# A change to a kernel

A Trainium2 kernel in Tile for eight cores. Each change is traced through the code before it is run; then its result is given, and at the end why.

## The inputs

From the reference program:

~~~python
kernel_name = 'mk_seq_postln_d1_jaxref_r8_8682ca'
_drawn_inputs = setup_float32
def setup_float32(seed: int=0):
    np.random.seed(seed)
    _w = jnp.asarray
    def _L0_attn_setup():
        import jax, jax.numpy as jnp
        import numpy as np
        import math
        B, T, E = (1, 256, 128)
        H = 16
        D = E // H
        L = 64
        key = jax.random.key(0)
        ks = jax.random.split(key, 7)
        s = lambda fan: 1.0 / math.sqrt(fan)
        return {'hidden_states': jax.random.normal(ks[0], (B, T, E), dtype=jnp.float32), 'Wq': jax.random.normal(ks[1], (E, E), dtype=jnp.float32) * s(E), 'Wk_down': jax.random.normal(ks[2], (L, E), dtype=jnp.float32) * s(E), 'Wv_down': jax.random.normal(ks[3], (L, E), dtype=jnp.float32) * s(E), 'q_to_latent': jax.random.normal(ks[4], (H, D, L), dtype=jnp.float32) * s(D), 'v_up': jax.random.normal(ks[5], (H, L, D), dtype=jnp.float32) * s(L), 'Wout': jax.random.normal(ks[6], (E, E), dtype=jnp.float32) * s(E)}
    _L0_attn_in = _L0_attn_setup()
    def _L0_ffn_setup():
        import jax, jax.numpy as jnp
        import numpy as np
        B, S, D = (4, 256, 128)
        E, H, TOP_K = (8, 256, 2)
        key = jax.random.key(0)
        k_x, k_g, k_w1, k_w2, k_w3 = jax.random.split(key, 5)
        s_d = 1.0 / np.sqrt(D)
        s_h = 1.0 / np.sqrt(H)
        return {'x': jax.random.normal(k_x, (B, S, D), dtype=jnp.float32), 'w_gate': jax.random.normal(k_g, (D, E), dtype=jnp.float32) * s_d, 'w1': jax.random.normal(k_w1, (E, D, H), dtype=jnp.float32) * s_d, 'w3': jax.random.normal(k_w3, (E, D, H), dtype=jnp.float32) * s_d, 'w2': jax.random.normal(k_w2, (E, H, D), dtype=jnp.float32) * s_h}
    _L0_ffn_in = _L0_ffn_setup()
    _d = {'L0_attn_hidden_states': _L0_attn_in['hidden_states'], 'L0_attn_Wq': _L0_attn_in['Wq'], 'L0_attn_Wk_down': _L0_attn_in['Wk_down'], 'L0_attn_Wv_down': _L0_attn_in['Wv_down'], 'L0_attn_q_to_latent': _L0_attn_in['q_to_latent'], 'L0_attn_v_up': _L0_attn_in['v_up'], 'L0_attn_Wout': _L0_attn_in['Wout'], 'L0_ffn_w_gate': _L0_ffn_in['w_gate'], 'L0_ffn_w1': _L0_ffn_in['w1'], 'L0_ffn_w3': _L0_ffn_in['w3'], 'L0_ffn_w2': _L0_ffn_in['w2']}
    _x0 = _d['L0_attn_hidden_states']
    _d['L0_attn_hidden_states'] = jax.random.normal(jax.random.fold_in(jax.random.key(0), 1), (16, 512, 128), dtype=_x0.dtype)
    del _x0
    return _d
def setup_float32(seed=0):
    import zlib
    import numpy as np
    out = dict(_drawn_inputs(seed))
    spreads = {}
    factors = {}
    for name, (base, spread) in spreads.items():
        noise = np.random.default_rng([zlib.crc32(name.encode()), seed]).standard_normal(out[name].shape)
        drawn = base * np.exp(spread * noise) if base else spread * noise
        out[name] = jnp.asarray(drawn.astype(out[name].dtype))
    for name, factor in factors.items():
        out[name] = (out[name] * factor).astype(out[name].dtype)
    return out
def setup_inputs():
    return {k: jnp.asarray(v).astype(jnp.bfloat16) for k, v in setup_float32(0).items()}
~~~

## The kernel

This version passes the check below.

~~~python
import concourse.bass as bass
import concourse.tile as tile
from concourse import mybir
BF = mybir.dt.bfloat16
F32 = mybir.dt.float32
ACT = mybir.ActivationFunctionType
ALU = mybir.AluOpType
GROUPS = [list(range(8))]
NB = 2
T = 512
H = 16
NE = 8
def input_shard_spec():
    return {"L0_attn_hidden_states": (("core_a", "core_b", "hbm"), None, None)}
def kernel(tc, ins, outs):
    nc = tc.nc
    hs = ins["L0_attn_hidden_states"]
    out = outs[0]
    with (
        tc.sbuf_pool(name="const", bufs=1) as cp,
        tc.sbuf_pool(name="work", bufs=3) as wp,
        tc.psum_pool(name="acc", bufs=1) as ap,
    ):
        warm = cp.tile([128, 512], BF, name="warm")
        nc.vector.memset(warm[:], 0.0)
        wact = cp.tile([128, 1], F32, name="wact")
        nc.scalar.activation(wact[:], warm[:, 0:1], ACT.Exp)
        identb = cp.tile([128, 128], BF, name="identb")
        nc.gpsimd.memset(identb[:], 1.0)
        nc.gpsimd.affine_select(identb[:], identb[:], pattern=[[-1, 128]], compare_op=ALU.is_equal, fill=0.0, base=0, channel_multiplier=1)
        q2l = cp.tile([128, 64], BF, name="q2l")
        nc.sync.dma_start(out=q2l[:], in_=ins["L0_attn_q_to_latent"].rearrange("h d l -> (h d) l"))
        x = [cp.tile([128, 4, 128], BF, name=f"x{b}") for b in range(NB)]
        nc.sync.dma_start(out=x[0][:].rearrange("p (f j) e -> p f j e", f=2), in_=hs[0].rearrange("(f p j) e -> p f j e", f=2, j=2))
        wkd = cp.tile([64, 128], BF, name="wkd")
        nc.sync.dma_start(out=wkd[:], in_=ins["L0_attn_Wk_down"][:, :])
        wq = cp.tile([128, 128], BF, name="wq")
        nc.sync.dma_start(out=wq[:], in_=ins["L0_attn_Wq"][:, :])
        wvd = cp.tile([64, 128], BF, name="wvd")
        nc.sync.dma_start(out=wvd[:], in_=ins["L0_attn_Wv_down"][:, :])
        vup = cp.tile([64, 16, 8], BF, name="vup")
        nc.sync.dma_start(out=vup[:], in_=ins["L0_attn_v_up"].rearrange("h l d -> l h d"))
        nc.sync.dma_start(out=x[1][:].rearrange("p (f j) e -> p f j e", f=2), in_=hs[1].rearrange("(f p j) e -> p f j e", f=2, j=2))
        wout = cp.tile([128, 128], BF, name="wout")
        nc.sync.dma_start(out=wout[:], in_=ins["L0_attn_Wout"][:, :])
        wgb = cp.tile([128, 8], BF, name="wgb")
        nc.sync.dma_start(out=wgb[:], in_=ins["L0_ffn_w_gate"][:, :])
        w1 = cp.tile([128, NE, 256], BF, name="w1")
        nc.sync.dma_start(out=w1[:], in_=ins["L0_ffn_w1"].rearrange("e d h -> d e h"))
        w3 = cp.tile([128, NE, 256], BF, name="w3")
        nc.sync.dma_start(out=w3[:], in_=ins["L0_ffn_w3"].rearrange("e d h -> d e h"))
        w2 = cp.tile([128, NE, 2, 128], BF, name="w2")
        nc.sync.dma_start(out=w2[:], in_=ins["L0_ffn_w2"].rearrange("e (c p) d -> p e c d", p=128))
        hm = cp.tile([128, 16], F32, name="hm")
        nc.gpsimd.memset(hm[:], 1.0)
        nc.gpsimd.affine_select(hm[:], hm[:], pattern=[[-8, 16]], compare_op=ALU.is_ge, fill=0.0, base=0, channel_multiplier=1)
        nc.gpsimd.affine_select(hm[:], hm[:], pattern=[[8, 16]], compare_op=ALU.is_ge, fill=0.0, base=7, channel_multiplier=-1)
        tri = cp.tile([128, 64], BF, name="tri")
        nc.gpsimd.memset(tri[:], 1.0)
        for o in (0, 64):
            nc.gpsimd.affine_select(tri[o : o + 64, :], tri[o : o + 64, :], pattern=[[1, 64]], compare_op=ALU.is_ge, fill=0.0, base=0, channel_multiplier=-1)
        vd = [cp.tile([128, 8, 8, 18], BF, name=f"vd{b}") for b in range(NB)]
        pz = [cp.tile([128, 2, 2, 2, 64], BF, name=f"pz{i}") for i in range(6)]
        xd = [cp.tile([128, 8, 2, 64], BF, name=f"xd{b}") for b in range(NB)]
        def fill_v(b):
            nc.gpsimd.memset(vd[b][:], 0.0)
            nc.gpsimd.memset(vd[b][0:64, :, :, 8:9], 1.0)
            nc.gpsimd.memset(vd[b][64:128, :, :, 17:18], 1.0)
        for t in pz:
            nc.gpsimd.memset(t[:, :, :, 0, :], 0.0)
        fill_v(0)
        km = [cp.tile([128, 8, 8, 2, 64], BF, name=f"km{b}") for b in range(NB)]
        wvT = cp.tile([128, 128], BF, name="wvT")
        wkT = cp.tile([128, 128], BF, name="wkT")
        wqT = cp.tile([128, 128], BF, name="wqT")
        woutT = cp.tile([128, 128], BF, name="woutT")
        wgh = cp.tile([128, 8], BF, name="wgh")
        wgl = cp.tile([128, 8], BF, name="wgl")
        ncs = cp.tile([128, 8], F32, name="ncs")
        onesq = cp.tile([128, 128], BF, name="onesq")
        q2lT = cp.tile([64, 128], BF, name="q2lT")
        xT = [cp.tile([128, T], BF, name=f"xT{b}") for b in range(NB)]
        qT = [cp.tile([128, T], BF, name=f"qT{b}") for b in range(NB)]
        kT = [cp.tile([128, T], BF, name=f"kT{b}") for b in range(NB)]
        pvt = [cp.tile([128, 4, 128], BF, name=f"pvt{b}") for b in range(NB)]
        x1 = [cp.tile([128, 4, 128], F32, name=f"x1{b}") for b in range(NB)]
        x1T = [cp.tile([128, T], BF, name=f"x1T{b}") for b in range(NB)]
        xg = [cp.tile([128, NE, T], BF, name=f"xg{b}") for b in range(NB)]
        gTs = [[cp.tile([128, 256], BF, name=f"gT{b}{f}") for f in range(2)] for b in range(NB)]
        expbase = cp.tile([128, 2], F32, name="expbase")
        rsall = cp.tile([128, 2, 2, 2, 16], F32, name="rsall")
        okt = cp.tile([128, 128], BF, name="okt")
        okc = cp.tile([128, 1], BF, name="okc")
        oki = cp.tile([1, 1], mybir.dt.int32, name="oki")
        ones = cp.tile([128, 1], BF, name="ones")
        eps = cp.tile([128, 1], F32, name="eps")
        neghalf = cp.tile([128, 2], F32, name="neghalf")
        identf = cp.tile([128, 128], F32, name="identf")
        iota8 = cp.tile([128, 8], F32, name="iota8")
        pools = {}
        def bank(tag="misc"):
            return ap.tile([128, 512], F32, name=tag)
        def big():
            return pools["big"].tile([128, 1024], F32, name="big")
        def tpose(dst, src, copy, ps):
            r, c = src.shape[0], src.shape[1]
            psb = ps[:].bitcast(BF)
            nc.tensor.transpose(psb[0:c, 0:r], src, identb[0:r, 0:r])
            copy(dst, psb[0:c, 0:r])
        def transpose_x(b, ps):
            psb = ps[:].bitcast(BF)
            for n in range(4):
                nc.tensor.transpose(psb[:, n * 128 : (n + 1) * 128], x[b][:, n, :], identb[:])
            return xT[b][:].rearrange("c (f p j) -> c f p j", f=2, j=2), psb[:, 0:512].rearrange("c (f j p) -> c f p j", f=2, j=2)
        def dup_x(b):
            nc.gpsimd.tensor_copy(xd[b][:], xT[b][:].rearrange("p (m s) -> p m s", m=8).unsqueeze(2).to_broadcast([128, 8, 2, 64]))
        def v_mm(b, half, tag):
            ps = bank(tag)
            for m in range(4):
                nc.tensor.matmul(ps[:, m * 128 : (m + 1) * 128], lhsT=xd[b][:, half * 4 + m, :, :].rearrange("p a s -> p (a s)"), rhs=wvT[:], start=True, stop=True)
            return ps[:].rearrange("p (m q a d) -> p m q a d", m=4, q=8, a=2)
        def v_evac(b, half, src):
            m = slice(half * 4, half * 4 + 4)
            nc.vector.tensor_copy(vd[b][0:64, m, :, 0:8], src[0:64, :, :, 0, :])
            nc.vector.tensor_copy(vd[b][64:128, m, :, 9:17], src[64:128, :, :, 1, :])
        def mask_k(b, q):
            for k in range(2):
                nc.vector.tensor_scalar(km[b][:, q, :, k, :], kT[b][:].rearrange("p (m s) -> p m s", m=8), hm[:, 2 * q + k : 2 * q + k + 1], None, op0=ALU.mult)
        def score(dst, b, q, m, t0, t1):
            nc.tensor.matmul(dst, lhsT=km[b][:, q, m, :, :].rearrange("p k s -> p (k s)"), rhs=qT[b][:, t0:t1], start=True, stop=True)
        def mask(dst, src):
            shape = list(src.shape)
            m = tri[:].unsqueeze(1)
            if len(shape) == 4:
                m = m.unsqueeze(1)
            nc.vector.tensor_tensor(dst, src, m.to_broadcast(shape), op=ALU.mult)
        slot = [0]
        normed = set()
        pvq = []
        late = []
        zn = [0]
        class Part:
            def __init__(self, b, f, held=False):
                self.b, self.f, self.acc = b, f, None
                self.held = [] if held else None
            def release(self):
                pvq.extend(self.held)
                self.held = None
            def mm(self, n, q, m, l):
                first = self.acc is None
                if first:
                    self.acc = bank("pv")
                o = self.acc[:, n * 144 + q * 18 : n * 144 + q * 18 + 18]
                nc.tensor.matmul(o, lhsT=l, rhs=vd[self.b][:, m, q, :], start=first, stop=True, skip_group_check=True)
            def normalise(self):
                rs = rsall[:, self.b, self.f, :, :]
                a4 = self.acc[:, 0:288].rearrange("p (n h d) -> p n h d", n=2, h=16)
                nc.vector.reciprocal(rs, a4[:, :, :, 8])
                for n in range(2):
                    nc.vector.tensor_tensor(
                        pvt[self.b][:, 2 * self.f + n, :].rearrange("p (h d) -> p h d", h=16),
                        a4[:, n, :, 0:8],
                        rs[:, n, :].unsqueeze(2).to_broadcast([128, 16, 8]),
                        op=ALU.mult,
                    )
                normed.add((self.b, self.f))
            def zz(self):
                zn[0] += 1
                return pz[zn[0] % 6]
            def pairs01(self, q):
                b, t = self.b, big()
                for i in range(2):
                    score(t[:, i * 256 : i * 256 + 256], b, q + i, 0, 0, 256)
                for i in range(2):
                    o = 512 + i * 256
                    score(t[:, o : o + 192], b, q + i, 1, 64, 256)
                    score(t[:, o + 192 : o + 256], b, q + i, 3, 192, 256)
                a, z = self.expo(t), self.zz()
                def masks():
                    d = a[:, 0:512].rearrange("p (i c s) -> p i c s", i=2, s=64)[:, :, 0, :]
                    mask(d, d)
                    mask(z[:, :, :, 1, :], a[:, 512:1024].rearrange("p (i c s) -> p i c s", i=2, s=64)[:, :, 0:4:3, :])
                l = []
                for i in range(2):
                    o = 512 + i * 256
                    l.append((0, q + i, 0, a[:, i * 256 : i * 256 + 128]))
                    l.append((1, q + i, 0, a[:, i * 256 + 128 : i * 256 + 256]))
                    l.append((0, q + i, 1, self.flat(z, i, 0)))
                    l.append((1, q + i, 1, a[:, o + 64 : o + 192]))
                    l.append((1, q + i, 3, self.flat(z, i, 1)))
                self.after(masks, l)
            def rest0(self):
                self.rest(2, 1, 128)
            def rest1(self):
                self.rest(6, 1, 384)
            def rest(self, m, n, t0):
                b, t = self.b, big()
                for q in range(8):
                    score(t[:, q * 128 : q * 128 + 128], b, q, m, t0, t0 + 128)
                a = self.expo(t)
                def masks():
                    d = a[:].rearrange("p (q c s) -> p q c s", q=8, s=64)[:, :, 0, :]
                    mask(d, d)
                self.after(masks, [(n, q, m, a[:, q * 128 : q * 128 + 128]) for q in range(8)])
            def below1(self, q):
                b, t = self.b, big()
                for m in range(4):
                    score(t[:, m * 256 : m * 256 + 256], b, q, m, 256, 512)
                a = self.expo(t)
                self.after(lambda: None, [(n, q, m, a[:, m * 256 + n * 128 : m * 256 + n * 128 + 128]) for n in range(2) for m in range(4)])
            def pairs1(self, q):
                b, t = self.b, big()
                for i in range(2):
                    o = i * 512
                    score(t[:, o : o + 256], b, q + i, 4, 256, 512)
                    score(t[:, o + 256 : o + 448], b, q + i, 5, 320, 512)
                    score(t[:, o + 448 : o + 512], b, q + i, 7, 448, 512)
                a, z = self.expo(t), self.zz()
                def masks():
                    v = a[:].rearrange("p (i c s) -> p i c s", i=2, s=64)
                    mask(v[:, :, 0, :], v[:, :, 0, :])
                    mask(z[:, :, :, 1, :], v[:, :, 4:8:3, :])
                l = []
                for i in range(2):
                    o = i * 512
                    l.append((0, q + i, 4, a[:, o : o + 128]))
                    l.append((1, q + i, 4, a[:, o + 128 : o + 256]))
                    l.append((0, q + i, 5, self.flat(z, i, 0)))
                    l.append((1, q + i, 5, a[:, o + 320 : o + 448]))
                    l.append((1, q + i, 7, self.flat(z, i, 1)))
                self.after(masks, l)
            def flat(self, z, i, k):
                return z[:, i, k, :, :].rearrange("p a s -> p (a s)")
            def expo(self, t):
                a = wp.tile([128, 1024], BF, name="a", bufs=14)
                last_exp[0] = nc.scalar.activation(a[:], t[:], ACT.Exp, scale=0.125)
                return a
            def after(self, masks, l):
                late.append(masks)
                ready = max(slot[0] + 4, 6)
                for x in l:
                    (pvq if self.held is None else self.held).append((ready, "mm", lambda x=x: self.mm(*x)))
                end_slot()
            def last(self):
                ready = pvq[-1][0]
                pvq.append((ready, "norm", self.normalise))
                pvq.append((ready, "gap", lambda: None))
        def run_pv(k):
            n = 0
            while pvq and n < k and pvq[0][0] <= slot[0]:
                _, kind, f = pvq[0]
                if kind != "mm" and n:
                    return
                pvq.pop(0)
                f()
                n = n + 1 if kind == "mm" else k
        def run_late(keep):
            while len(late) > keep:
                late.pop(0)()
        free = []
        last_exp = [None]
        order = mybir.DependencyInfo(mybir.DependencyClass.NoSync, mybir.DependencyReason.DATA)
        active = []
        waiting = []
        finished = set()
        def step():
            if waiting and waiting[0][0] in normed and all(free or (slot[0] - f) % 2 == 1 or slot[0] - f >= 13 for f, _, _ in active):
                key, g = waiting.pop(0)
                active.append((slot[0], key, g))
            for t in sorted(active, key=lambda t: -((slot[0] - t[0]) % 2)):
                if next(t[2], "end") == "end":
                    active.remove(t)
                    finished.add(t[1])
        def end_slot():
            step()
            run_pv(12)
            f = todo.pop(slot[0], None)
            if f is not None:
                f()
            run_late(3)
            slot[0] += 1
        todo = {}
        def layernorm(src, on_act=False):
            st = wp.tile([128, 2, 6], F32, name="st")
            mv = wp.tile([128, 2, 2], F32, name="mv")
            rstd = wp.tile([128, 2], F32, name="rstd")
            for i in range(2):
                nc.vector.bn_stats(st[:, i, :], src[:, i, :])
            for i in range(2):
                nc.vector.bn_aggr(mv[:, i, :], st[:, i, :])
            if on_act:
                nc.scalar.activation(rstd[:], mv[:, :, 1], ACT.Sqrt, bias=eps[:])
                nc.vector.reciprocal(rstd[:], rstd[:])
            else:
                nc.gpsimd.tensor_scalar(rstd[:], mv[:, :, 1], 1e-5, None, op0=ALU.add)
                nc.gpsimd.tensor_tensor(rstd[:], rstd[:], neghalf[:], op=ALU.pow)
            def scale(dst, eng):
                for i in range(2):
                    last = eng.tensor_scalar(dst[:, i, :], src[:, i, :], mv[:, i, 0:1], rstd[:, i : i + 1], op0=ALU.subtract, op1=ALU.mult)
                return last
            scale.mean = [mv[:, i, 0:1] for i in range(2)]
            scale.rstd = rstd[:]
            return scale
        def check_sums(dst):
            r = rsall[:].rearrange("p b f n h -> p (b f n h)")
            nc.vector.tensor_scalar(okt[:], r, 1e-20, None, op0=ALU.is_ge)
            nc.vector.scalar_tensor_tensor(okt[:], r, 1e20, okt[:], op0=ALU.is_le, op1=ALU.mult)
            nc.vector.tensor_reduce(dst, okt[:], axis=mybir.AxisListType.X, op=ALU.min)
        def post(b, f):
            s2 = slice(2 * f, 2 * f + 2)
            s256 = slice(256 * f, 256 * f + 256)
            psb = bank()[:].bitcast(BF)
            hT = wp.tile([128, 256], BF, name="hT")
            for n in range(2):
                nc.tensor.transpose(psb[:, n * 128 : (n + 1) * 128], pvt[b][:, 2 * f + n, :], identb[:])
            yield
            (nc.scalar.copy if free else nc.vector.tensor_copy)(hT[:], psb[:, 0:256])
            if not free:
                yield
            ps = bank()
            hTj = hT[:].rearrange("c (p j) -> c j p", j=2)
            xTj = xT[b][:, s256].rearrange("c (p j) -> c j p", j=2)
            for j in range(2):
                nc.tensor.matmul(ps[:, j * 128 : (j + 1) * 128], lhsT=hTj[:, j, :], rhs=woutT[:], start=True, stop=True)
            for j in range(2):
                o = ps[:, 256 + 8 * j : 264 + 8 * j]
                nc.tensor.matmul(o, lhsT=hTj[:, j, :], rhs=wgh[:], start=True, stop=False)
                nc.tensor.matmul(o, lhsT=hTj[:, j, :], rhs=wgl[:], start=False, stop=False)
                nc.tensor.matmul(o, lhsT=xTj[:, j, :], rhs=wgb[:], start=False, stop=True)
            yield
            r = wp.tile([128, 2, 128], F32, name="r")
            nc.vector.tensor_tensor(r[:].rearrange("p n d -> p (n d)"), x[b][:, s2, :].rearrange("p n d -> p (n d)"), ps[:, 0:256], op=ALU.add)
            lr = wp.tile([128, 2, 8], F32, name="lr")
            nc.vector.tensor_copy(lr[:].rearrange("p n e -> p (n e)"), ps[:, 256:272])
            scale = layernorm(r)
            lg = wp.tile([128, 2, 8], F32, name="lg")
            for n in range(2):
                nc.vector.scalar_tensor_tensor(lg[:, n, :], ncs[:], scale.mean[n], lr[:, n, :], op0=ALU.mult, op1=ALU.add)
            top = wp.tile([128, 2, 8], F32, name="top")
            ix = wp.tile([128, 2, 8], mybir.dt.uint16, name="ix")
            th = wp.tile([128, 2, 2], F32, name="th2")
            m1 = wp.tile([128, 2, 8], F32, name="m1")
            m2 = wp.tile([128, 2, 8], F32, name="m2")
            g = wp.tile([128, 2, 8], BF, name="g")
            ixf = wp.tile([128, 2, 2], F32, name="ixf")
            yield
            for n in range(2):
                nc.vector.max(top[:, n, :], lg[:, n, :])
            nc.vector.tensor_tensor(th[:, :, 0:1], top[:, :, 0:1], top[:, :, 1:2], op=ALU.subtract)
            on_pool = True
            if on_pool:
                nc.gpsimd.tensor_tensor(th[:, :, 0], th[:, :, 0], scale.rstd, op=ALU.mult)
                nc.gpsimd.tensor_tensor(th[:, :, 0], expbase[:], th[:, :, 0], op=ALU.pow)
            for n in range(2):
                nc.vector.max_index(ix[:, n, :], top[:, n, :], lg[:, n, :])
            nc.vector.tensor_copy(ixf[:], ix[:, :, 0:2])
            nc.vector.tensor_tensor(m1[:], iota8[:].unsqueeze(1).to_broadcast([128, 2, 8]), ixf[:, :, 0:1].to_broadcast([128, 2, 8]), op=ALU.is_equal)
            nc.vector.tensor_tensor(m2[:], iota8[:].unsqueeze(1).to_broadcast([128, 2, 8]), ixf[:, :, 1:2].to_broadcast([128, 2, 8]), op=ALU.is_equal)
            yield
            if not on_pool:
                nc.vector.tensor_tensor(th[:, :, 0], th[:, :, 0], scale.rstd, op=ALU.mult)
            scale(x1[b][:, s2, :], nc.vector)
            yield
            if not on_pool:
                nc.scalar.activation(th[:, :, 0:1], th[:, :, 0:1], ACT.Tanh, scale=0.5)
            ps = bank()
            for n in range(2):
                nc.tensor.transpose(ps[:, n * 128 : (n + 1) * 128], x1[b][:, 2 * f + n, :], identf[:])
            yield
            if on_pool:
                nc.vector.tensor_scalar(th[:, :, 0:1], th[:, :, 0:1], 1.0, None, op0=ALU.add)
                nc.vector.reciprocal(th[:, :, 0:1], th[:, :, 0:1])
                nc.vector.tensor_scalar(th[:, :, 1:2], th[:, :, 0:1], -1.0, 1.0, op0=ALU.mult, op1=ALU.add)
            else:
                nc.vector.tensor_scalar(th[:, :, 1:2], th[:, :, 0:1], -0.5, 0.5, op0=ALU.mult, op1=ALU.add)
                nc.vector.tensor_scalar(th[:, :, 0:1], th[:, :, 0:1], 0.5, 0.5, op0=ALU.mult, op1=ALU.add)
            nc.vector.tensor_tensor(m2[:], m2[:], th[:, :, 1:2].to_broadcast([128, 2, 8]), op=ALU.mult)
            nc.vector.tensor_tensor(m1[:], m1[:], th[:, :, 0:1].to_broadcast([128, 2, 8]), op=ALU.mult)
            nc.vector.tensor_tensor(g[:], m1[:], m2[:], op=ALU.add)
            nc.vector.tensor_copy(x1T[b][:, s256], ps[:, 0:256])
            if not free:
                yield
            psb = bank()[:].bitcast(BF)
            for n in range(2):
                nc.tensor.transpose(psb[0:8, n * 128 : (n + 1) * 128], g[:, n, :], identb[:])
            yield
            gT = gTs[b][f]
            nc.vector.tensor_copy(gT[0:8, :], psb[0:8, 0:256])
            gd = tc.dram_tile([8, 256], BF, name=f"gd{b}{f}")
            nc.sync.dma_start(out=gd[:], in_=gT[0:8, :])
            gb = cp.tile([128, NE, 256], BF, name=f"gb{b}{f}")
            nc.sync.dma_start(out=gb[:], in_=gd[:].partition_broadcast(128))
            for _ in range(6):
                yield
            V, P = (nc.vector, 4), (nc.gpsimd, 2)
            plan = {(0, 0): [P, P, P, P], (0, 1): [V, P, P], (1, 0): [P, P, P, P], (1, 1): [V, P, P]}[b, f]
            e = NE - sum(n for _, n in plan)
            for eng, n in plan:
                eng.tensor_tensor(xg[b][:, e : e + n, s256], gb[:, e : e + n, :], x1T[b][:, s256].unsqueeze(1).to_broadcast([128, n, 256]), op=ALU.mult)
                e += n
                yield
                if not free:
                    yield
        def up(w, b, f, e, src):
            t = pools["unit"].tile([128, 512], F32, name="unit")
            s = slice(256 * f, 256 * f + 256)
            rhs = src[b][:, s] if w is w1 else src[b][:, e, s]
            for c in range(2):
                nc.tensor.matmul(t[:, c * 256 : (c + 1) * 256], lhsT=w[:, e, c * 128 : (c + 1) * 128], rhs=rhs, start=True, stop=True)
            return t
        def down(y, e, hx):
            for j in range(2):
                for c in range(2):
                    nc.tensor.matmul(y[:, j * 128 : (j + 1) * 128], lhsT=hx[:, c * 256 + j * 128 : c * 256 + j * 128 + 128], rhs=w2[:, e, c, :], start=(e == 0 and c == 0 and j == 0), stop=(e == NE - 1 and c == 1), skip_group_check=True)
        held = []
        sync = mybir.DependencyInfo(mybir.DependencyClass.Sync, mybir.DependencyReason.DATA)
        def finish(b, f, y, eng, flags):
            w = 258 if flags else 256
            mine = cp.tile([128, w], BF, name=f"mine{b}{f}")
            every = cp.tile([128, 8, w], BF, name=f"every{b}{f}")
            r = wp.tile([128, 2, 128], F32, name="r")
            nc.vector.tensor_tensor(r[:].rearrange("p n d -> p (n d)"), x1[b][:, 2 * f : 2 * f + 2, :].rearrange("p n d -> p (n d)"), y[:, 0:256], op=ALU.add)
            if flags:
                nc.gpsimd.memset(mine[:, 257:258], 0.0)
                check_sums(mine[:, 256:257])
            scale = layernorm(r, (b, f) == (1, 1))
            yield
            scaled = scale(mine[:, 0:256].rearrange("p (n d) -> p n d", n=2), eng)
            def store():
                return nc.sync.dma_start(out=out.rearrange("(r b) (f p j) d -> b f p r (j d)", b=2, f=2, j=2)[b, f], in_=every[:, :, 0:256])
            for s in held:
                tc.add_manual_dep(s().ins, scaled.ins.name, sync, reason="store behind")
            del held[:]
            with tc.collective(replica_groups=GROUPS, shared_outs=[every[:]], sems=1) as cc:
                (recv,) = cc.sems
                cc.remote_dma_broadcast_einops(every[:], mine[:], remote_sem=recv, repeat="R p f -> S p R f")
                cc.wait_inc(recv, 16, acquire=[every[:]])
            if (b, f) == (1, 0):
                held.append(store)
            else:
                store()
            if flags:
                for _ in range(13):
                    yield
                nc.vector.tensor_reduce(okc[:], every[:, :, 256], axis=mybir.AxisListType.X, op=ALU.min)
                yield
                ps = pools["unit"].tile([128, 512], F32, name="unit")
                nc.tensor.matmul(ps[0:1, 0:1], lhsT=okc[:], rhs=ones[:], start=True, stop=True)
                yield
                nc.vector.tensor_copy(oki[:], ps[0:1, 0:1])
        def slow_attention(b):
            sel2 = cp.tile([64, 16, 64], BF, name="sel2")
            neg = cp.tile([128, 128], F32, name="neg")
            mT = cp.tile([64, T], BF, name="mT")
            nc.gpsimd.memset(sel2[:], -1.0)
            for o in (0, 32):
                nc.gpsimd.affine_select(sel2[o : o + 32, :, :], sel2[o : o + 32, :, :], pattern=[[-1, 16], [0, 64]], compare_op=ALU.is_equal, fill=0.0, base=0, channel_multiplier=1)
            nc.gpsimd.memset(neg[:], 0.0)
            nc.gpsimd.affine_select(neg[:], neg[:], pattern=[[-1, 128]], compare_op=ALU.is_ge, fill=-1e30, base=0, channel_multiplier=1)
            for n in range(4):
                mx = wp.tile([128, 16], F32, name="mx")
                hl = wp.tile([128, 64], BF, name="hl")
                nc.vector.memset(hl[:], 0.0)
                for h in range(H):
                    w = 128 * n + 128
                    ps = pools["slow"].tile([128, 512], F32, name="s")
                    nc.tensor.matmul(ps[:, 0:w], lhsT=qT[b][:, 128 * n : w], rhs=km[b][:, h // 2, 0 : 2 * n + 2, h % 2, :], start=True, stop=True)
                    nc.vector.tensor_tensor(ps[:, w - 128 : w], ps[:, w - 128 : w], neg[:], op=ALU.add)
                    nc.vector.tensor_reduce(mx[:, h : h + 1], ps[:, 0:w], axis=mybir.AxisListType.X, op=ALU.max)
                nc.vector.tensor_copy(hl[:, 0:16], mx[:])
                nc.vector.tensor_tensor(hl[:, 32:48], mx[:], hl[:, 0:16], op=ALU.subtract)
                psb = bank()[:].bitcast(BF)
                nc.tensor.transpose(psb[0:64, 0:128], hl[:], identb[:])
                nc.vector.tensor_copy(mT[:, 128 * n : 128 * n + 128], psb[0:64, 0:128])
            for f in range(2):
                p = Part(b, f)
                for q in range(8):
                    for m in range(4 * f + 4):
                        t0, t1 = max(64 * m, 256 * f), 256 * f + 256
                        c0 = t0 - 256 * f
                        ps = pools["slow"].tile([128, 512], F32, name="s")
                        nc.tensor.matmul(ps[:, c0:256], lhsT=km[b][:, q, m, :, :].rearrange("p k s -> p (k s)"), rhs=qT[b][:, t0:t1], start=True, stop=False)
                        nc.tensor.matmul(ps[:, c0:256], lhsT=sel2[:, 2 * q : 2 * q + 2, :].rearrange("p k s -> p (k s)"), rhs=mT[:, t0:t1], start=False, stop=True)
                        a = wp.tile([128, 256], BF, name="as")
                        nc.scalar.activation(a[:, c0:256], ps[:, c0:256], ACT.Exp, scale=0.125)
                        if 64 * m >= 256 * f:
                            for o in (0, 64):
                                d = a[o : o + 64, c0 : c0 + 64]
                                nc.gpsimd.affine_select(d, d, pattern=[[1, 64]], compare_op=ALU.is_ge, fill=0.0, base=0, channel_multiplier=-1)
                            if c0 % 128:
                                nc.vector.memset(a[:, c0 - 64 : c0], 0.0)
                        for n in range(c0 // 128, 2):
                            p.mm(n, q, m, a[:, 128 * n : 128 * n + 128])
                p.normalise()
        def slow():
            for b in range(NB):
                slow_attention(b)
            for b in range(NB):
                for f in range(2):
                    for _ in post(b, f):
                        pass
            for b in range(NB):
                for f in range(2):
                    y = bank("pv")
                    for e in range(NE):
                        t1 = up(w1, b, f, e, x1T)
                        u = wp.tile([128, 512], BF, name="u", bufs=6)
                        nc.scalar.activation(u[:], t1[:], ACT.Silu)
                        t3 = up(w3, b, f, e, xg)
                        hx = wp.tile([128, 512], BF, name="hx", bufs=6)
                        nc.vector.tensor_tensor(hx[:], u[:], t3[:], op=ALU.mult)
                        down(y, e, hx)
                    for _ in finish(b, f, y, nc.vector, False):
                        pass
        def first():
            fill = bank("pv")
            def keep_warm(n):
                for _ in range(n):
                    nc.tensor.matmul(fill[:, 0:256], lhsT=warm[:, 0:128], rhs=warm[:, 0:256], start=True, stop=True)
            keep_warm(8)
            tpose(q2lT[:], q2l[:], nc.vector.tensor_copy, big())
            keep_warm(3)
            ps = big()
            nc.tensor.matmul(ps[:, 0:128], lhsT=wkd[:], rhs=q2lT[:], start=True, stop=True)
            nc.vector.tensor_copy(wkT[:], ps[:, 0:128])
            dst, src = transpose_x(0, big())
            nc.vector.tensor_copy(dst[:, 0, :, :], src[:, 0, :, :])
            nc.scalar.copy(dst[:, 1, :, :], src[:, 1, :, :])
            dup_x(0)
            tpose(wqT[:], wq[:], nc.scalar.copy, big())
            keep_warm(4)
            ps = big()
            nc.tensor.matmul(ps[:, 0:512], lhsT=wkT[:], rhs=xT[0][:], start=True, stop=True)
            nc.scalar.copy(kT[0][:], ps[:, 0:512])
            ps = big()
            nc.tensor.matmul(ps[:, 0:512], lhsT=wqT[:], rhs=xT[0][:], start=True, stop=True)
            nc.scalar.copy(qT[0][:], ps[:, 0:512])
            for q in range(2):
                mask_k(0, q)
            keep_warm(9)
            for q in range(8):
                nc.gpsimd.memset(km[1][:, q, :, :, :], 0.0)
            def side0():
                ps = bank()
                nc.tensor.matmul(ps[:, 0:128], lhsT=wvd[:], rhs=vup[:].rearrange("l h d -> l (h d)"), start=True, stop=True)
                yield
                nc.vector.tensor_copy(wvT[:], ps[:, 0:128])
                yield
                va, vb = v_mm(0, 0, "misc"), v_mm(0, 1, "pv")
                yield
                v_evac(0, 0, va)
                yield
                v_evac(0, 1, vb)
                fill_v(1)
                nc.gpsimd.memset(onesq[:], 1.0)
                dst, src = transpose_x(1, bank())
                yield
                for f in range(2):
                    nc.vector.tensor_copy(dst[:, f, :, :], src[:, f, :, :])
                dup_x(1)
                yield
                ps = bank()
                nc.tensor.matmul(ps[:], lhsT=wkT[:], rhs=xT[1][:], start=True, stop=True)
                yield
                nc.vector.tensor_copy(kT[1][:], ps[:])
                for h in range(H):
                    s8 = slice(8 * h, 8 * h + 8)
                    nc.sync.dma_start(out=km[1][s8, h // 2, :, h % 2, :], in_=kT[1][s8, :].rearrange("p (m s) -> p m s", m=8))
                yield
                ps = bank()
                nc.tensor.matmul(ps[:], lhsT=wqT[:], rhs=xT[1][:], start=True, stop=True)
                yield
                nc.vector.tensor_copy(qT[1][:], ps[:])
                yield
                va = v_mm(1, 0, "misc")
                yield
                v_evac(1, 0, va)
                yield
                va = v_mm(1, 1, "misc")
                yield
                v_evac(1, 1, va)
                yield
                ps = bank()
                nc.tensor.matmul(ps[:, 128:136], lhsT=wout[:], rhs=wgb[:], start=True, stop=True)
                nc.tensor.matmul(ps[:, 144:152], lhsT=onesq[:], rhs=wgb[:], start=True, stop=True)
                tpose(woutT[:], wout[:], nc.vector.tensor_copy, ps)
                nc.vector.tensor_copy(wgh[:], ps[:, 128:136])
                nc.vector.tensor_tensor(wgl[:], ps[:, 128:136], wgh[:], op=ALU.subtract)
                nc.vector.tensor_scalar(ncs[:], ps[:, 144:152], -1.0, None, op0=ALU.mult)
                nc.gpsimd.memset(neghalf[:], -0.5)
                nc.gpsimd.memset(eps[:], 1e-5)
                nc.gpsimd.memset(ones[:], 1.0)
                nc.gpsimd.memset(expbase[:], 0.36787944117144233)
                nc.gpsimd.tensor_copy(identf[:], identb[:])
                nc.gpsimd.iota(iota8[:], pattern=[[1, 8]], base=0, channel_multiplier=0, allow_small_or_imprecise_dtypes=True)
            normed.add("go")
            waiting.append(("go", side0()))
            for b, f in ((0, 0), (0, 1), (1, 0), (1, 1)):
                waiting.append(((b, f), post(b, f)))
            for k, l in ((0, (2, 3)), (1, (4,)), (2, (5,)), (3, (6,)), (4, (7,))):
                todo[k] = lambda l=l: [mask_k(0, q) for q in l]
        def attention0():
            p, p1 = Part(0, 0), Part(0, 1, held=True)
            for q in range(0, 8, 2):
                if q < 6:
                    p1.below1(q // 2)
                p.pairs01(q)
            p.rest0()
            p.last()
            p1.release()
            p1.pairs1(0)
            for q in range(3, 8):
                p1.below1(q)
                if q % 2 == 1:
                    p1.pairs1(q - 1)
            p1.rest1()
            p1.last()
        def attention1():
            p = Part(1, 0)
            for q in range(0, 8, 2):
                p.pairs01(q)
            p.rest0()
            p.last()
            p = Part(1, 1)
            p.rest1()
            for q in range(0, 8, 2):
                if q == 6:
                    p.pairs1(q)
                p.below1(q)
                p.below1(q + 1)
                if q != 6:
                    p.pairs1(q)
            p.last()
        def second():
            pend = []
            ys = {}
            def run_down(keep):
                while len(pend) > keep:
                    b, f, e, hx = pend.pop(0)
                    if e == 0:
                        ys[b, f] = bank("pv")
                    down(ys[b, f], e, hx)
                    if e == NE - 1:
                        last = (b, f) == (1, 1)
                        active.append((-100, ("out", b, f), finish(b, f, ys[b, f], nc.vector if last else nc.gpsimd, (b, f) == (0, 0))))
            def half_slot():
                slot[0] += 1
                run_late(0)
                run_pv(100)
                step()
            def multiply(b, f, e, u):
                while (b, f) not in finished:
                    half_slot()
                t3 = up(w3, b, f, e, xg)
                hx = wp.tile([128, 512], BF, name="hx", bufs=6)
                if e % 2 == 1 and (b, f, e) != (1, 1, NE - 1):
                    h3 = wp.tile([128, 512], BF, name="h3", bufs=4)
                    nc.scalar.copy(h3[:], t3[:])
                    nc.vector.tensor_tensor(hx[:], u[:], h3[:], op=ALU.mult)
                else:
                    nc.vector.tensor_tensor(hx[:], u[:], t3[:], op=ALU.mult)
                pend.append((b, f, e, hx))
                run_down(2)
            prev = None
            for b, f in ((0, 0), (0, 1), (1, 0), (1, 1)):
                for e in range(NE):
                    t1 = up(w1, b, f, e, x1T)
                    u = wp.tile([128, 512], BF, name="u", bufs=6)
                    tc.add_manual_dep(nc.scalar.activation(u[:], t1[:], ACT.Silu).ins, last_exp[0].ins.name, order, reason="order")
                    half_slot()
                    if prev is not None:
                        multiply(*prev)
                    prev = (b, f, e, u)
            multiply(*prev)
            nc.scalar.activation(wact[:], eps[:], ACT.Sqrt)
            run_down(0)
            while active:
                half_slot()
        E = mybir.EngineType
        with tc.psum_pool(name="big", bufs=3) as pools["big"]:
            with tc.manual_schedule(engines={E.PE, E.DVE, E.Activation}):
                first()
                attention0()
            with tc.manual_schedule(engines={E.PE, E.DVE, E.Activation, E.Pool}):
                attention1()
        with tc.psum_pool(name="unit", bufs=6, reuse_waits="tile") as pools["unit"]:
            with tc.manual_schedule(engines={E.Activation, E.Pool}):
                free.append(1)
                second()
        with tc.psum_pool(name="slow", bufs=2) as pools["slow"], tc.psum_pool(name="units", bufs=4) as pools["unit"]:
            ok = nc.values_load(oki[:], min_val=0, max_val=128)
            with tc.If(ok != 128):
                slow()
~~~

## The check

Each version is built for the chip and then run in the instruction-level simulator with its race detector on. The run must end, and the outputs must be finite and agree with the reference within bounds. A version can fail by a data race, a semaphore race, a deadlock, NaN or inf, wrong values, a read of memory that it has not written, or a refusal by the build. The simulator fills memory that was never written with NaN and refuses most reads of bytes that still belong to an earlier tile. Tile gives a tile its slot at its first write; tiles of one tag take their slots in the order in which the code first writes them, while other ready work may be reordered; a deadlock over slots is found when the kernel is built.

## Change 1, to the kernel above

~~~diff
--- before.py
+++ after.py
@@ -559,6 +559,7 @@
                     nc.vector.tensor_copy(dst[:, f, :, :], src[:, f, :, :])
                 dup_x(1)
                 yield
+                yield
                 ps = bank()
                 nc.tensor.matmul(ps[:], lhsT=wkT[:], rhs=xT[1][:], start=True, stop=True)
                 yield
~~~

### Trace

1. The diff has one hunk: in `side0()`, after `dup_x(1)` and its `yield`, a second bare `yield` is added. No instruction, shape or semaphore changes. Every later piece of `side0` (kT[1], qT[1], both `v_mm(1, ...)` halves, the `woutT`/`wgh` block) moves one slot later, and with it each use of the `bank()` tag "misc".

2. Slot map. Each `after` calls `end_slot`, which runs `step()`, `run_pv(12)`, `todo`, `run_late(3)`, then increments `slot[0]`. `attention0` gives below1/pairs01 alternately in slots 0 to 5, `pairs01(6)` in 6, `rest0` in 7, `pairs1(0)` in 8, and `rest1` in 17. `attention1` starts at slot 18.

3. `side0` becomes active at slot 0 with f=0 and takes one piece per slot. Old: transposes of x[1] at slot 4, copies at 5, kT matmul 6, kT copy 7, qT matmul 8, copy 9, `v_mm(1, 0)` 10, evac 11, `v_mm(1, 1)` 12, evac 13, final block 14. New: empty piece at 6, kT matmul 7, copy and DMAs 8, qT 9 and 10, `v_mm(1, 0)` 11, evac 12, `v_mm(1, 1)` 13, evac 14, final block 15.

4. Do readers of batch 1 data now come before the writers? km[1] is filled by the DMAs at slot 8, qT[1] at 10, and vd[1] at 14. `attention1` scores start at slot 18 and its PV products at 22 or later. That order survives.

5. When does `post(0, 0)` start? Part (0,0) queues 10 matmuls ready at 6 (`max(slot[0] + 4, 6)`, slot 1), 10 at 7, 10 at 9, 10 at 10, and 8 at 11 from `rest0`. `last()` adds "norm" ready at 11. Slots 6, 7, 9 and 10 drain ten each; slot 11 drains 8 and returns at "norm" because n is nonzero. Slot 12 runs `normalise`, after that slot's `step()`. So `(0, 0)` is in `normed` for the step of slot 13.

6. At slot 13 the test `(slot[0] - f) % 2 == 1` for `side0` gives 13 % 2 = 1, so `post(0, 0)` is activated with f=13 while `side0` is still active. The sort puts odd ages first: `side0` (13), then `post` (0).

7. Old order there: slot 13 `v_evac(1, 1, va)` and then post's `psb = bank()` transposes; slot 14 post (age 1) copies hT and then `side0` takes its final bank; slot 15 post takes a bank. Each "misc" tile is fully read before the next is first written.

8. New order: slot 13 `side0` runs `va = v_mm(1, 1, "misc")`, writing a misc tile. Then post's first piece allocates another `bank()` and transposes `pvt` into it. At slot 14 post has age 1 and goes first: `(nc.scalar.copy if free else nc.vector.tensor_copy)(hT[:], psb[:, 0:256])`, with `free` empty, so on the Vector engine. Only afterwards does `side0` run `v_evac(1, 1, va)`, also on the Vector engine.

9. Is there a second slot for "misc"? `tc.psum_pool(name="acc", bufs=1)` gives one bank to "misc" and one to "pv"; "big" has 3 tiles of 4096 bytes, 6 banks. The Trainium skill's PSUM page counts 8 banks of 2 KiB per partition, so all 8 are taken. `bank` passes no `bufs` override.

10. Could reordering break the tie? The block is under `tc.manual_schedule(engines={E.PE, E.DVE, E.Activation})`, where PE and DVE keep the written order. The post transposes need the slot of `va`, which is freed only after `v_evac`. `v_evac` stands behind the hT copy on the Vector engine. The hT copy needs the transposes. That is a closed cycle: transposes, v_evac, hT copy, transposes.

11. Remaining place: the final block at slot 15 comes first (age 15 odd) and writes `woutT` and `wgh` before post's matmuls of the same slot (age 2). That ordering would hold, but it lies beyond the cycle.

12. The interleaving is fixed by Python counters, so the cycle occurs on every schedule. No earlier read of stale or unwritten bytes was found. The forecast is a deadlock over the single "misc" slot, found when the kernel is built.

Verdict before the run: it deadlocks (chance of passing: 3 in 100).

### Result

The version deadlocked.

~~~text
concourse.bass_interp.DeadlockException: Deadlock detected!
Tile misc_519 (needed by I-521, InstMatmult from kernel.py::315) is waiting for a slot of tag 'misc' (without tag= or offset=, a tile's tag is its name) of pool 'acc' (bufs=1); all of that tag's slots are held by misc_514.
If the tiles on a line above must be live at the same time, raise bufs= for their tag or give some of them another tag.
Core 0, ins I-522, InstMatmult from kernel.py::315 deadlocked waiting for instruction I-521, InstMatmult from kernel.py::315 to start in instruction I-522
Core 0, ins I-526, InstMatmult from kernel.py::130 deadlocked waiting for instruction I-522, InstMatmult from kernel.py::315 to start in instruction I-526
Core 0, ins I-527, InstMatmult from kernel.py::130 deadlocked waiting for instruction I-526, InstMatmult from kernel.py::130 to start in instruction I-527
Core 0, ins I-528, InstMatmult from kernel.py::130 deadlocked waiting for instruction I-526, InstMatmult from kernel.py::130 to start in instruction I-528
Core 0, ins I-531, InstActivation from kernel.py::236 deadlocked waiting for instruction I-528, InstMatmult from kernel.py::130 to complete in instruction I-531
Core 0, ins I-531, InstActivation from kernel.py::236 deadlocked waiting for instruction I-527, InstMatmult from kernels/t
~~~

## Trying a fix

Steps 8 to 10 found this fault. Likely misc_514 is the `v_mm(1, 1, "misc")` tile and misc_519 the one for post(0, 0)'s transposes, I-521 and I-522 (line 315). A repair can put `v_evac(1, 1, va)` back before those transposes.

~~~diff
--- before.py
+++ after.py
@@ -577,5 +577,4 @@
                 yield
                 v_evac(1, 0, va)
-                yield
                 va = v_mm(1, 1, "misc")
                 yield
~~~

The added yield stays, so kT[1], qT[1] and `v_mm(1, 0)` keep their later slots. Slot 12 now evacuates the first half and then writes the second; slot 13 evacuates it before post(0, 0) transposes; the final block returns to slot 14, after the hT copy. The new risk is two misc tiles in slot 12, but the first is read by an already written copy before the second is written. From slot 13 the passing order returns, so little risk remains. Chance of passing: 95 in 100.

The patched version passed the check.

The pass confirms that issuing `v_evac(1, 1, va)` ahead of post(0, 0)'s transposes removes the deadlock; it does not itself identify misc_514, and the patched version was not run on a chip. The patch cures the fault. The added `yield` stays, but the second `v_mm` half loses its slot of distance from the first evacuation, and `v_evac(1, 1, va)` and the final block return to their old slots 13 and 14.

## Why change 1 failed

The deciding rule is that a tag's slot frees only after the last access to the tile that holds it. It comes from Tile's slot allocation: `ap` has `bufs=1`, so a second "misc" tile cannot be written while the first still has a reader to come. In the passing kernel `v_evac(1, 1, va)` was issued in slot 13, ahead of post's transposes, and that order protected the single slot.

On a chip. The build stops while the instructions are being ordered, so no program exists and nothing reaches a chip.

The trace in hindsight. Steps 6, 8 and 10 decided it: the activation at slot 13, the swapped order at slot 14 and the closed cycle over the single "misc" slot.

Step 10 rests on the inference that `tc.manual_schedule` keeps the written order on PE and DVE. The message supports it for PE, where I-526 waits for I-522 to start and I-522 for I-521; the DVE half is not in the printed lines. The failing result shows that no other ready work broke the cycle. The patched version, which restores the passing order from slot 13 on, is consistent with that reading.

To carry over. When a `yield` is added to or removed from a generator interleaved with another by slot parity, recompute for the overlapping slots which one goes first. Where every slot of a tag is held, check that no engine that keeps its written order has, ahead of the last access that frees a slot, an instruction that depends, directly or through other instructions, on the next tile of that tag.
